# A change to a kernel

A Trainium2 kernel in Tile for eight cores. Each change is traced through the code before it is run; then its result is given, and at the end why.

## The reference

~~~python
import numpy as np
import jax
import jax.numpy as jnp
def _softmax(x, axis=-1):
    return jax.nn.softmax(x, axis=axis)
def _gelu(x):
    return jax.nn.gelu(x, approximate=True)
def _silu(x):
    return jax.nn.silu(x)
def _sigmoid(x):
    return jax.nn.sigmoid(x)
def _layernorm(x, axis=-1, eps=1e-05):
    m = jnp.mean(x, axis=axis, keepdims=True)
    v = jnp.var(x, axis=axis, keepdims=True)
    return (x - m) / jnp.sqrt(v + eps)
def _scatter_add(tgt, idx, src, axis=0):
    return tgt.at[idx].add(src)
def _segment_sum(src, seg, n):
    return jax.ops.segment_sum(src, seg, n)
kernel_name = 'mk_adj_resnorm_d1_adj_r2_d9d0b1'
def setup_float32(seed: int=0):
    np.random.seed(seed)
    _w = jnp.asarray
    def _rec_inputs():
        import jax
        import jax.numpy as jnp
        _gk = jax.random.key(0)
        x = -0.0005207 + 1.001 * jax.random.normal(jax.random.fold_in(_gk, 1), (8192, 128), jnp.float32)
        _a = jax.random.bernoulli(jax.random.fold_in(_gk, 2), 0.000488281, (8192, 8192))
        _a = jnp.logical_or(_a, jnp.swapaxes(_a, -1, -2))
        _a = jnp.logical_or(_a, jnp.eye(8192, dtype=bool))
        _af = _a.astype(jnp.float32)
        adj = _af
        return (x, adj)
    x, adj = _rec_inputs()
    def _L0_gnn_setup():
        import jax, jax.numpy as jnp
        import numpy as np
        NEG_INF = -9000000000000000.0
        NEG_SLOPE = 0.2
        key = jax.random.key(0)
        k1, k2, k3, k4 = jax.random.split(key, 4)
        N, d_in, d_out = (4096, 128, 128)
        x = jax.random.normal(k1, (N, d_in), dtype=jnp.float32)
        adj = jax.random.randint(k2, (N, N), 0, 2).astype(jnp.float32)
        W = jax.random.normal(k3, (d_in, d_out), dtype=jnp.float32) * (1.0 / np.sqrt(d_in))
        a = jax.random.normal(k4, (2 * d_out,), dtype=jnp.float32) * (1.0 / np.sqrt(2 * d_out))
        return {'x': x, 'adj': adj, 'W': W, 'a': a}
    _L0_gnn_all = _L0_gnn_setup()
    _L0_gnn_in = {k: v for k, v in _L0_gnn_all.items() if k in ('W', 'a')}
    del _L0_gnn_all
    return {'x': x, 'adj': adj, 'L0_gnn_W': _L0_gnn_in['W'], 'L0_gnn_a': _L0_gnn_in['a']}
def reference_float32(x, adj, L0_gnn_W, L0_gnn_a):
    import jax
    import jax.numpy as jnp
    def _L0_gnn_ref(x, adj, W, a):
        import jax, jax.numpy as jnp
        import numpy as np
        NEG_INF = -9000000000000000.0
        NEG_SLOPE = 0.2
        d_out = W.shape[1]
        Wh = x @ W
        e_src = Wh @ a[:d_out]
        e_dst = Wh @ a[d_out:]
        e = jax.nn.leaky_relu(e_src[:, None] + e_dst[None, :], NEG_SLOPE)
        N = Wh.shape[0]
        mask = (adj > 0) | jnp.eye(N, dtype=bool)
        e = jnp.where(mask, e, NEG_INF)
        alpha = jax.nn.softmax(e, axis=1)
        h = alpha @ Wh
        return h
    x = _layernorm(x + _L0_gnn_ref(x, adj, L0_gnn_W, L0_gnn_a), axis=-1)
    return x
_drawn_inputs = setup_float32
def setup_float32(seed=0):
    import zlib
    import numpy as np
    out = dict(_drawn_inputs(seed))
    spreads = {}
    factors = {}
    for name, (base, spread) in spreads.items():
        noise = np.random.default_rng([zlib.crc32(name.encode()), seed]).standard_normal(out[name].shape)
        drawn = base * np.exp(spread * noise) if base else spread * noise
        out[name] = jnp.asarray(drawn.astype(out[name].dtype))
    for name, factor in factors.items():
        out[name] = (out[name] * factor).astype(out[name].dtype)
    return out
def setup_inputs():
    return {k: jnp.asarray(v).astype(jnp.bfloat16) for k, v in setup_float32(0).items()}
def reference(**inputs):
    out = reference_float32(**{k: v.astype(jnp.float32) for k, v in inputs.items()})
    return jax.tree.map(lambda v: v.astype(jnp.bfloat16), out)
~~~

## The kernel

This version passes the check below.

~~~python
from concourse import bass, mybir
from concourse.libnrt import PhysicalAddress, get_dma_mask_from_physical, logical_to_physical_core_id
BF = mybir.dt.bfloat16
F32 = mybir.dt.float32
Alu = mybir.AluOpType
Act = mybir.ActivationFunctionType
AX = mybir.AxisListType
ENG = mybir.EngineType
D = 128
R = 1024
RT = R // 128
U = 32
NP = 4
PC = 2
NO = RT // PC
LIM = 40.0
LOGK = -40.0
TCLIP = 100.0
SMIN = -LIM - 0.625
def input_shard_spec():
    return {"adj": (("core_a", "core_b", "hbm"), None), "x": (("core_a", "core_b", "hbm"), None)}
def kernel(tc, ins, outs):
    nc = tc.nc
    x, adj, W, a = ins["x"], ins["adj"], ins["L0_gnn_W"], ins["L0_gnn_a"]
    out = outs[0]
    SYNC = mybir.DependencyInfo(mybir.DependencyClass.Sync, mybir.DependencyReason.DATA)
    LAG = 4
    order, nb = [], 0
    for c in range(16):
        order.append((0, c))
        if c not in (4, 7, 10, 13):
            order.append((1, nb))
            nb += 1
    order += [(1, c) for c in range(nb, 16)]
    batches = [[u, u + 1] for u in range(0, 32, 2)]
    POOL_UNITS = {1, 4, 6, 9, 11, 14, 16, 18, 21, 23, 25}
    NBUF = 13
    with (
        tc.sbuf_pool(name="const", bufs=1) as cp,
        tc.sbuf_pool(name="adjp", bufs=NBUF) as ap_,
        tc.sbuf_pool(name="work", bufs=3) as wp,
        tc.psum_pool(name="psum", bufs=1) as pp,
        tc.manual_schedule(),
    ):
        def const(name, shape, dtype=F32):
            return cp.tile(shape, dtype, name=name)
        x_own = const("x_own", [128, RT, D], BF)
        w_sb = const("w_sb", [128, D], BF)
        a_sb = const("a_sb", [128, 2, D], BF)
        ident = const("ident", [128, 128], BF)
        ident_f = const("ident_f", [128, 128])
        zero = const("zero", [128, 512], BF)
        eps = const("eps", [128, 1])
        ones = const("ones", [128, 1], BF)
        smin = const("smin", [128, 2])
        logk = const("logk", [128, 1])
        prod = const("prod", [128, 2, D])
        wa = const("wa", [128, 2])
        wa4 = const("wa4", [128, 4], BF)
        wlo = const("wlo", [128, 2])
        wsb = const("wsb", [128, 2, 128], BF)
        wmean = const("wmean", [128, 1])
        wc = const("wc", [128, D], BF)
        xT = [const(f"xT{al}", [128, 2, 64, 4], BF) for al in range(2)]
        xTn = [xT[n // 4][:].rearrange("d h q t -> d (h q t)")[:, n % 4 * 128:n % 4 * 128 + 128] for n in range(RT)]
        xTo = [xT[al][:].rearrange("d h q t -> d t (h q)") for al in range(2)]
        xw_own = [const(f"xw_own{k}", [128, 2, D], BF) for k in range(NP)]
        xw = const("xw", [128, NP, 8, 2, D], BF)
        c_own = const("c_own", [128, RT])
        bt = const("bt", [128, 8, 2, RT])
        b_col, tcol = bt[:, :, 0, :], bt[:, :, 1, :]
        bt_own = const("bt_own", [128, 2, RT])
        bo, t_own = bt_own[:, 0, :], bt_own[:, 1, :]
        s_own = const("s_own", [128, RT])
        ts0 = const("ts0", [128, RT, 4])
        rb = const("rb", [128, 2, 2, 256], BF)
        adjd = const("adjd", [128, RT], BF)
        ro = const("ro", [128, RT])
        wo = const("wo", [128, RT])
        nod = const("nod", [128, RT])
        dfix = const("dfix", [128, RT])
        dg = const("dg", [128, RT, 128], BF)
        rec = const("rec", [128, D + 1])
        every = const("every", [128, 8, RT, D], BF)
        y_all = const("y_all", [128, RT, D], BF)
        xc = const("xc", [128, RT, D])
        xs = const("xs", [128, RT])
        xm = const("xm", [128, RT])
        zs = const("zs", [128, RT, 2, 64])
        v = const("v", [128, RT, D])
        s_cl = [zs[:, 0:4].rearrange("p t h q -> p (t h q)"), v[:, 0:4].rearrange("p t d -> p (t d)")]
        vj = const("vj", [128, PC, D], BF)
        ss = const("ss", [128, RT])
        tclip = const("tclip", [128, RT])
        sq = const("sq", [128, 8, RT])
        okp = const("okp", [128, 1])
        okb = const("okb", [128, 1], BF)
        cnt = const("cnt", [1, 1], mybir.dt.int32)
        rstd = const("rstd", [128, RT])
        rs = const("rs", [128, RT])
        nc.sync.dma_start(out=x_own[:].rearrange("p (a t) d -> p a t d", a=2), in_=x[:, :].rearrange("(a p t) d -> p a t d", a=2, t=4))
        nc.scalar.dma_start(out=w_sb[:], in_=W[:, :])
        nc.sync.dma_start(out=a_sb[:], in_=a[:].rearrange("(o k d) -> o k d", o=1, k=2).to_broadcast([128, 2, D]))
        adj_v = adj[:, :].rearrange("(a p t) (r k j) -> p a t k r j", a=2, t=4, r=8, k=NP)
        adj_t = []
        def load_adj(after=None, part=None):
            u = len(adj_t) - (part == 1)
            if part != 1:
                adj_t.append(ap_.tile([128, 4, 2, 256], BF, name="at"))
            at = adj_t[u]
            al, c = order[u]
            k, r = c // 4, c % 4 * 2
            i = slice(0, 2) if part is None else slice(part, part + 1)
            ld = nc.sync.dma_start(out=at[:, :, i], in_=adj_v[:, al, :, k, r:r + 2, :][:, :, i])
            if after is not None:
                tc.add_manual_dep(ld.ins, after.ins.name, SYNC, reason="behind the exchange")
        for _ in range(2):
            load_adj()
        load_adj(part=0)
        pid = nc.sync.partition_id()
        nc.gpsimd.memset(ident[:], 1.0)
        nc.gpsimd.affine_select(out=ident[:], in_=ident[:], pattern=[[-1, 128]], compare_op=Alu.is_equal,
                                fill=0.0, base=0, channel_multiplier=1)
        nc.vector.memset(zero[:], 0.0)
        nc.vector.memset(logk[:], LOGK)
        nc.vector.memset(smin[:, 0:1], -SMIN)
        nc.vector.memset(smin[:, 1:2], LOGK - 0.8 * SMIN)
        nc.vector.memset(eps[:], 1e-5)
        nc.vector.memset(ones[:], 1.0)
        nc.vector.tensor_copy(ident_f[:], ident[:])
        y_every = nc.dram_tensor("y_every", [128, 8, RT * D], BF)
        ccm = tc.collective(replica_groups=[list(range(8))], shared_outs=[bt[:], xw[:], every[:], y_every[:]], sems=2 + NP + NO)
        cc = ccm.__enter__()
        PT = [pp.tile([128, 2, 1024], BF, name=f"pt{i}") for i in range(3)]
        def pt_bf(i):
            return PT[i % 3][:].rearrange("p h (e t q) -> p h e t q", e=4, t=4)
        def pt_f32(i):
            return PT[i % 3][:].bitcast(F32)
        zT = [pp.tile([128, 512], F32, name=f"zT{al}") for al in range(2)]
        sc = zT[1][:, 256:256 + RT * 4].rearrange("p (n k) -> p n k", k=4)
        for _ in range(6):
            nc.tensor.matmul(zT[1][:, :], zero[:, 0:128], zero[:], start=True, stop=True)
        nc.vector.tensor_tensor(prod[:], a_sb[:], w_sb[:].rearrange("p (o d) -> p o d", o=1).to_broadcast([128, 2, D]),
                                Alu.mult)
        nc.vector.tensor_reduce(out=wa[:], in_=prod[:], axis=AX.X, op=Alu.add)
        ptx = [PT[h][:].rearrange("p a (k r) -> p a k r", r=128) for h in range(2)]
        for h in range(2):
            for k in range(4):
                nc.tensor.transpose(ptx[h][:, 0, k, :], x_own[:, h * 4 + k, :], ident[:])
        nc.scalar.activation(vj[:, 0, :], w_sb[:], Act.Copy, accum_out=wmean[:])
        nc.vector.tensor_copy(xTo[0], ptx[0][:, 0, 0:4])
        nc.scalar.copy(xTo[1], ptx[1][:, 0, 0:4])
        nc.gpsimd.tensor_copy(wa4[:, 0:2], wa[:])
        nc.gpsimd.tensor_tensor(wlo[:], wa[:], wa4[:, 0:2], Alu.subtract)
        nc.gpsimd.tensor_copy(wa4[:, 2:4], wlo[:])
        nc.scalar.mul(wmean[:], wmean[:], -1.0 / D)
        nc.scalar.activation(wc[:], w_sb[:], Act.Identity, bias=wmean[:])
        for n in range(RT):
            nc.tensor.matmul(sc[:, n, :], xTn[n], wa4[:], start=True, stop=True)
        for k in range(2):
            nc.vector.tensor_scalar(wsb[:, k, :], zero[:, 0:128], wa4[:, 2 * k:2 * k + 1], None, Alu.add)
        nc.vector.tensor_copy(ts0[:], sc)
        t_inst = nc.vector.tensor_tensor(t_own, ts0[:, :, 1], ts0[:, :, 3], Alu.add)
        nc.vector.tensor_scalar(tclip[:], t_own, TCLIP, -TCLIP, Alu.min, Alu.max)
        nc.scalar.activation(bo, tclip[:], Act.Exp, bias=logk[:], scale=0.8)
        nc.scalar.activation(c_own[:], tclip[:], Act.Exp, scale=0.2)
        pw = pt_f32(0).rearrange("p a (n d) -> p a n d", d=D)
        sbc = [zT[0][:], pt_f32(2)[:, 0, :]]
        def pw_of(n):
            return zT[1][:, n * 128:(n + 1) * 128] if n < 2 else pw[:, n // 4, n % 4, :]
        def mm_xw(n):
            nc.tensor.matmul(pw_of(n), xTn[n], wc[:], start=True, stop=True)
        mm_xw(0)
        mm_xw(1)
        for al in range(2):
            for h in range(2):
                for k in range(2):
                    nc.tensor.matmul(sbc[al][:, h * 256:(h + 1) * 256], wsb[:, k, :],
                                     xT[al][:, h].rearrange("d q t -> d t q"),
                                     start=k == 0, stop=k == 1)
        for n in range(2, RT):
            mm_xw(n)
        def evac_xw(k, engine):
            c = c_own[:, 2 * k:2 * k + 2]
            if k == 1:
                pass
            elif engine is nc.vector:
                nc.vector.tensor_copy(xw_own[k][:, :, D - 1], c)
            else:
                nc.scalar.copy(xw_own[k][:, :, D - 1], c)
            for e in range(2):
                n = 2 * k + e
                src, dst = pw_of(n)[:, 0:D - 1], xw_own[k][:, e, 0:D - 1]
                if engine is nc.vector:
                    last = nc.vector.tensor_scalar(dst, src, c[:, e:e + 1], None, Alu.mult)
                else:
                    last = nc.scalar.activation(dst, src, Act.Copy, scale=c[:, e:e + 1])
            return last
        nc.scalar.activation(s_cl[0], sbc[0], Act.Relu, bias=smin[:, 0:1])
        e_inst = evac_xw(0, nc.vector)
        nc.vector.tensor_scalar(s_cl[1], sbc[1], SMIN, None, Alu.max)
        inc = cc.remote_dma_broadcast_einops(
            bt[:].rearrange("p r i n -> p r (i n)"), bt_own[:].rearrange("p i n -> p (i n)"), remote_sem=cc.sems[0],
            repeat="R p f -> S p R f")
        def send_xw(k):
            inc = cc.remote_dma_broadcast_einops(
                xw[:, k].rearrange("p r e d -> p r (e d)"), xw_own[k][:].rearrange("p n d -> p (n d)"),
                remote_sem=cc.sems[1 + k], repeat="R p f -> S p R f")
            cc.wait_inc(cc.sems[1 + k], inc, acquire=[xw[:, k]])
        send_xw(0)
        cc.wait_inc(cc.sems[0], inc, acquire=[bt[:]])
        for al in range(2):
            rba = rb[:, al].rearrange("p h f -> p (h f)")
            nc.scalar.activation(rba, s_cl[al], Act.Exp, bias=(smin[:, 1:2], logk[:])[al], scale=-0.8)
        for k in range(1, NP):
            evac_xw(k, nc.scalar)
        nc.gpsimd.tensor_copy(rec[:, 0:D - 1], ident_f[:, 0:D - 1])
        nc.gpsimd.tensor_scalar(rec[:, D - 1:D], ident_f[:, D - 1:D], 1.0, None, Alu.subtract)
        nc.gpsimd.tensor_copy(rec[:, D:D + 1], ident_f[:, D - 1:D])
        def scores():
            nc.vector.tensor_tensor(s_own[:], ts0[:, :, 0], ts0[:, :, 2], Alu.add)
            nc.vector.tensor_scalar(wo[:], s_own[:], SMIN, None, Alu.max)
        def diagonal():
            nc.vector.tensor_scalar(nod[:], adjd[:], 0.0, None, Alu.is_le)
            nc.vector.tensor_tensor(wo[:], bo, ro[:], Alu.max)
            nc.vector.tensor_tensor(dfix[:], wo[:], nod[:], Alu.mult)
        def in_range():
            nc.vector.tensor_tensor(sq[:], tcol, tcol, Alu.mult)
            nc.vector.tensor_scalar(sq[:], sq[:], LIM * LIM, None, Alu.is_le)
            nc.vector.tensor_reduce(out=okp[:], in_=sq[:], axis=AX.XY, op=Alu.min)
            nc.vector.tensor_copy(okb[:], okp[:])
        def diag_matrix(n):
            nc.scalar.activation(dg[:, n, :], ident[:], Act.Copy, scale=dfix[:, n:n + 1])
        def row_sum(t):
            nc.scalar.activation(xc[:, t, :], x_own[:, t, :], Act.Copy, accum_out=xs[:, t:t + 1])
        def center(t):
            nc.scalar.activation(xc[:, t, :], x_own[:, t, :], Act.Identity, bias=xm[:, t:t + 1])
        vjobs = {2: scores, 6: diagonal, 12: in_range}
        sjobs = {3: [lambda: [row_sum(t) for t in range(3)]],
                 4: [lambda: nc.scalar.activation(ro[:], wo[:], Act.Exp, bias=logk[:], scale=-0.8), lambda: [row_sum(t) for t in range(3, 5)]],
                 5: [lambda: [row_sum(t) for t in range(5, 8)]],
                 6: [lambda: nc.scalar.mul(xm[:], xs[:], -1.0 / D), lambda: [center(t) for t in range(2)]],
                 7: [lambda: [diag_matrix(n) for n in range(4)]], 8: [lambda: [diag_matrix(n) for n in range(4, 8)]],
                 9: [lambda: [center(t) for t in range(2, 5)]], 10: [lambda: [center(t) for t in range(5, 8)]]}
        pts, pTs, gts = {}, {}, {}
        def tile_of(c, e):
            return c // 4, c % 4 * 2 + e // 2, e % 2
        def stage_tr(u):
            at = adj_t[u]
            pt = pt_bf(u + 1)
            for e in range(4):
                for t in range(4):
                    for h in range(2):
                        q = slice(h * 64, (h + 1) * 64)
                        nc.tensor.transpose(pt[:, h, e, t, :], at[q, t, e // 2, e % 2 * 128:e % 2 * 128 + 128], ident[q, q])
            pts[u] = pt
        def stage_g(u):
            al, c = order[u]
            if al:
                return
            gt = wp.tile([128, 2, 2, 4, 256], BF, name="gt", bufs=7)
            gts[c] = gt
            for e in range(4):
                k, r, e2 = tile_of(c, e)
                n = 2 * k + e2
                nc.vector.tensor_scalar(gt[:, :, :, e, :].rearrange("p a h f -> p (a h) f"),
                                        rb[:].rearrange("p a h f -> p (a h) f"), b_col[:, r, n:n + 1], None, Alu.max)
        def stage_ew(u):
            al, c = order[u]
            pT = wp.tile([128, 2, 4, 256], BF, name="pT", bufs=7)
            g = gts[c][:, al].rearrange("p h e r -> p (h e r)")
            f = lambda ap: ap.rearrange("p h e r -> p (h e r)")
            pin = pts[u].rearrange("p h e t q -> p (h e t q)")
            if u in POOL_UNITS:
                av = wp.tile([128, 2048], BF, name="av", bufs=2)
                nc.scalar.activation(av[:], pin, Act.Sign)
                last = nc.gpsimd.tensor_tensor(f(pT[:]), av[:], g, Alu.mult)
            else:
                last = nc.vector.tensor_tensor(f(pT[:]), pin, g, Alu.min)
            pTs[u] = pT
            return last
        done = [0, 0]
        def stage_mm(u, part=None):
            al, c = order[u]
            for e in range(4):
                k, r, e2 = tile_of(c, e)
                w = 256 if part is None else 128
                p = pTs[u][:, :, e, w * (part or 0):w * (part or 0) + w].rearrange("p h (t q) -> p t h q", q=64)
                nc.tensor.matmul(zT[al][:, 2 * w * (part or 0):2 * w * (part or 0) + 2 * w], xw[:, k, r, e2, :], p,
                                 start=(not done[al] and e == 0), stop=(part is not None or done[al] == (15, 13)[al] and e == 3), skip_group_check=part is not None)
            if part == 0:
                return
            done[al] += 1
            if done[al] == 12:
                for n in range(4 * al, 4 * al + 4):
                    h, q0 = n % 4 // 2, n % 2 * 32
                    z = zT[al][:].rearrange("d (t h q) -> d t h q", h=2, q=64)
                    nc.tensor.matmul(
                        z[:, :, h, q0:q0 + 32], xw_own[n // 2][:, n % 2, :], dg[:, n, :].rearrange("k (q t) -> k t q", t=4),
                        start=False, stop=False, skip_group_check=True)
        out_v = out[:, :].rearrange("(r a p t) d -> p a r t d", r=8, a=2, t=4)
        def evac_z(t0, n):
            al, f = t0 // 4, t0 % 4 * 128
            for i, copy in enumerate((nc.scalar.copy, nc.vector.tensor_copy)):
                t = t0 + i * n // 2
                c = f + i * n * 64
                copy(zs[:, t:t + n // 2].rearrange("p t h q -> p (t h q)"), zT[al][:, c:c + n * 64])
        def project(t0, n, slot):
            ph = pt_f32(slot).rearrange("p a (b d) -> p (a b) d", d=1024 // n)
            for k in range(n):
                nc.tensor.matmul(ph[:, k, 0:D + 1], zs[:, t0 + k, :, :].rearrange("p h q -> p (h q)"), rec[:], start=True, stop=True)
            return ph
        def residual(t0, n, ph):
            nc.vector.reciprocal(rs[:, t0:t0 + n], ph[:, :, D])
            for k in range(n):
                t = t0 + k
                nc.vector.scalar_tensor_tensor(v[:, t, :], ph[:, k, 0:D], rs[:, t:t + 1], xc[:, t, :], Alu.mult, Alu.add)
                nc.scalar.activation(vj[:, k % PC, :], v[:, t, :], Act.Square, accum_out=ss[:, t:t + 1])
            ts_ = slice(t0, t0 + n)
            nc.scalar.activation(rstd[:, ts_], ss[:, ts_], Act.Sqrt, bias=eps[:], scale=1.0 / D)
        def finish(t0, n, engine):
            ts_ = slice(t0, t0 + n)
            nc.vector.reciprocal(rstd[:, ts_], rstd[:, ts_])
            for t in range(t0, t0 + n):
                engine.tensor_scalar(y_all[:, t, :], v[:, t, :], rstd[:, t:t + 1], None, Alu.mult)
        def to_rank0(cs):
            for arm in tc.SwitchCoreId([ENG.Pool, ENG.SP]):
                rank = arm.logical % 8
                first = arm.logical - rank
                node = arm.node_id_4
                dst = logical_to_physical_core_id(first, node)
                for c in cs:
                    ts_ = slice(c * PC, (c + 1) * PC)
                    al, t0 = c * PC // 4, c * PC % 4
                    sem = cc.sems[1 + NP + c]
                    if rank:
                        pa = PhysicalAddress.from_phys(dst, node_id=node)
                        cc.remote_dma(every[:, rank, ts_, :], y_all[:, ts_, :], remote_sem=sem, pid=pa.pnc, routing_id=pa.rid,
                                      dma_engine_mask=get_dma_mask_from_physical(int(arm) % 128, dst))
                    else:
                        inc = sum(bin(get_dma_mask_from_physical(logical_to_physical_core_id(first + r, node), dst)).count("1")
                                  for r in range(1, 8))
                        cc.wait_inc(sem, inc, acquire=[every[:, 1:8, ts_, :]])
                        nc.sync.dma_start(out=out_v[:, al, 0, t0:t0 + PC, :], in_=y_all[:, ts_, :])
                        nc.sync.dma_start(out=out_v[:, al, 1:8, t0:t0 + PC, :], in_=every[:, 1:8, ts_, :])
        load_adj(after=t_inst, part=1)
        done_units = []
        sched = {}
        for b, us in enumerate(batches):
            for u in us:
                sched.setdefault(b + (1 if u not in POOL_UNITS else 3), []).append(u)
        stage_g(0)
        stage_g(1)
        for b in range(len(batches) + 1):
            us = batches[b] if b < len(batches) else []
            for u in us:
                stage_tr(u)
                if b == 0:
                    for _ in range((3, 9)[u]):
                        nc.tensor.matmul(zT[1][:], zero[:, 0:128], zero[:], start=True, stop=True)
            ew = sorted(us, key=lambda u: u not in POOL_UNITS)
            for u in ew:
                if u not in POOL_UNITS:
                    stage_ew(u)
            for u in ew:
                if u in POOL_UNITS:
                    stage_ew(u)
            if b in vjobs:
                vjobs[b]()
            for u in batches[b + 1] if b + 1 < len(batches) else []:
                stage_g(u)
            if b in (0, 4, 7):
                if b == 0:
                    nc.vector.tensor_copy(xw_own[1][:, :, D - 1], c_own[:, 2:4])
                send_xw({0: 1, 4: 2, 7: 3}[b])
            while len(adj_t) < min(U, [8, 9, 12, 14, 16][b] if b < 5 else U, len(done_units) + 2 + NBUF):
                load_adj()
            if b == 2:
                nc.sync.dma_start(
                    out=adjd[:], in_=adj[:, :].flatten()[bass.ds(pid * R, R, 8 * R + 1)].rearrange("(n p) -> p n", n=RT))
            done_units.extend(us)
            if b == 13:
                nc.scalar.activation(rs[:, 0:1], eps[:], Act.Sqrt)
            for job in sjobs.get(b, []):
                job()
            if us and us[-1] == U - 1:
                ph = project(0, 4, 0)
                cn = pt_f32(0)[0:1, 0, 200:201]
                nc.tensor.matmul(cn, okb[:], ones[:], start=True, stop=True)
                nc.vector.tensor_copy(cnt[:], cn)
                residual(0, 4, ph)
            for u in sched.get(b, []):
                if u < U - 2:
                    stage_mm(u)
                if done[0] == 16 and u == 26:
                    evac_z(0, 4)
        last = [U - 2, U - 1]
        for u in last:
            stage_mm(u, 0)
        evac_z(4, 2)
        for u in last:
            stage_mm(u, 1)
        ph2 = project(4, 2, 1)
        finish(0, 4, nc.gpsimd)
        to_rank0([0, 1])
        residual(4, 2, ph2)
        evac_z(6, 2)
        ph3 = project(6, 2, 2)
        finish(4, 2, nc.vector)
        to_rank0([2])
        residual(6, 2, ph3)
        finish(6, 2, nc.vector)
        to_rank0([3])
        safe = nc.values_load(cnt[0:1, 0:1], min_val=0, max_val=128)
        with tc.If(safe < 128):
            def flat(dtype):
                at = ap_.tile([128, 4, 2, 256], BF, name="at")
                return at[:].rearrange("p t r c -> p (t r c)").bitcast(dtype)[:, 0:1024]
            small = const("small", [128, 16])
            mx = const("mx", [128, 8])
            t_row = nc.dram_tensor("t_row", [8 * R], F32)
            for r in range(8):
                nc.gpsimd.dma_start(out=t_row[r * R:(r + 1) * R].rearrange("(n p) -> p n", p=128), in_=tcol[:, r, :])
            def chunk(n, ch):
                at, tr, pen = flat(BF), flat(F32), flat(F32)
                nc.gpsimd.dma_start(out=at, in_=adj[n * 128:(n + 1) * 128, ch * R:(ch + 1) * R])
                nc.gpsimd.dma_start(out=tr, in_=t_row[ch * R:(ch + 1) * R].rearrange("(o c) -> o c", o=1).to_broadcast([128, R]))
                nc.vector.tensor_scalar(pen, at, 0.0, -1e30, Alu.is_le, Alu.mult)
                return tr, pen
            def lrelu(dst, src):
                nc.vector.scalar_tensor_tensor(dst, src, 0.2, src, Alu.mult, Alu.max)
            for n in range(RT):
                s, t = s_own[:, n:n + 1], t_own[:, n:n + 1]
                neg_m, wd, u0, u1 = (small[:, i:i + 1] for i in range(4))
                for ch in range(8):
                    tr, pen = chunk(n, ch)
                    nc.vector.tensor_tensor(pen, pen, tr, Alu.add)
                    nc.vector.tensor_reduce(out=mx[:, ch:ch + 1], in_=pen, axis=AX.X, op=Alu.max)
                nc.vector.tensor_reduce(out=u0, in_=mx[:], axis=AX.X, op=Alu.max)
                nc.vector.tensor_tensor(u0, u0, t, Alu.max)
                nc.vector.tensor_tensor(u0, u0, s, Alu.add)
                lrelu(u1, u0)
                nc.vector.tensor_scalar(neg_m, u1, -1.0, None, Alu.mult)
                zf = zT[0]
                for ch in range(8):
                    tr, pen = chunk(n, ch)
                    z, l, p = flat(F32), flat(F32), flat(BF)
                    nc.vector.tensor_scalar(z, tr, s, None, Alu.add)
                    lrelu(l, z)
                    nc.vector.tensor_scalar(z, tr, TCLIP, -TCLIP, Alu.min, Alu.max)
                    nc.vector.scalar_tensor_tensor(l, z, -0.2, l, Alu.mult, Alu.add)
                    nc.vector.tensor_tensor(l, l, pen, Alu.add)
                    nc.scalar.activation(p, l, Act.Exp, bias=neg_m)
                    pt = PT[ch % 3][:].rearrange("p a (i r) -> p a i r", r=128)
                    for i in range(RT):
                        nc.tensor.transpose(pt[:, 0, i, :], p[:, i * 128:(i + 1) * 128], ident[:])
                    pTf = flat(BF)
                    nc.vector.tensor_copy(pTf, pt[:, 0].rearrange("p i r -> p (i r)"))
                    for i in range(RT):
                        nc.tensor.matmul(zf[:, 0:D], pTf[:, i * 128:(i + 1) * 128], xw[:, i // 2, ch, i % 2, :],
                                         start=ch == 0 and i == 0, stop=False)
                nc.vector.tensor_tensor(u0, s, t, Alu.add)
                lrelu(u1, u0)
                nc.vector.scalar_tensor_tensor(u1, tclip[:, n:n + 1], -0.2, u1, Alu.mult, Alu.add)
                nc.scalar.activation(wd, u1, Act.Exp, bias=neg_m)
                nc.vector.tensor_tensor(wd, wd, nod[:, n:n + 1], Alu.mult)
                nc.vector.tensor_scalar(dg[:, n, :], ident[:], wd, None, Alu.mult)
                nc.tensor.matmul(zf[:, 0:D], dg[:, n, :], xw_own[n // 2][:, n % 2, :], start=False, stop=True)
                h, xr = flat(F32)[:, 0:D], flat(BF)[:, 0:D]
                nc.gpsimd.dma_start(out=xr, in_=x[n * 128:(n + 1) * 128, :])
                nc.vector.reciprocal(u0, zf[:, D - 1:D])
                nc.vector.tensor_scalar(h[:, 0:D - 1], zf[:, 0:D - 1], u0, None, Alu.mult)
                nc.vector.tensor_reduce(out=u1, in_=h[:, 0:D - 1], axis=AX.X, op=Alu.add)
                nc.vector.tensor_scalar(h[:, D - 1:D], u1, -1.0, None, Alu.mult)
                nc.vector.tensor_tensor(h, h, xr, Alu.add)
                nc.vector.tensor_reduce(out=u0, in_=h, axis=AX.X, op=Alu.add)
                nc.vector.tensor_scalar(u0, u0, -1.0 / D, None, Alu.mult)
                nc.vector.tensor_scalar(h, h, u0, None, Alu.add)
                sqh = flat(F32)[:, 0:D]
                nc.vector.tensor_tensor(sqh, h, h, Alu.mult)
                nc.vector.tensor_reduce(out=u0, in_=sqh, axis=AX.X, op=Alu.add)
                nc.scalar.activation(u1, u0, Act.Sqrt, bias=eps[:], scale=1.0 / D)
                nc.vector.reciprocal(u0, u1)
                nc.vector.tensor_scalar(y_all[:, n, :], h, u0, None, Alu.mult)
            inc = cc.remote_dma_broadcast_einops(
                y_every[:], y_all[:].rearrange("p n d -> p (n d)"), remote_sem=cc.sems[1 + NP + NO], repeat="R p f -> S p R f")
            cc.wait_inc(cc.sems[1 + NP + NO], inc, acquire=[y_every[:]])
            nc.gpsimd.dma_start(out=out[:, :].rearrange("(r n p) d -> p r n d", r=8, p=128),
                              in_=y_every[:].rearrange("p r (n d) -> p r n d", n=RT))
        ccm.__exit__(None, None, None)
~~~

## The check

Each version is built for the chip and then run in the instruction-level simulator with its race detector on. The run must end, and the outputs must be finite and agree with the reference within bounds. A version can fail by a data race, a semaphore race, a deadlock, NaN or inf, wrong values, a read of memory that it has not written, or a refusal by the build. The simulator fills memory that was never written with NaN and refuses most reads of bytes that still belong to an earlier tile. Tile gives a tile its slot at its first write; tiles of one tag take their slots in the order in which the code first writes them, while other ready work may be reordered; a deadlock over slots is found when the kernel is built. The race detector takes semaphore waits and drains, with what follows from them, as order. Queue order serves between TensorE's matmuls and transposes, except in the row-tile case below; on another engine it does not order a compute instruction's write after an earlier compute instruction's read, whatever the distance. It also counts as data races, when nothing orders them, two engines on one PSUM bank and 32-partition quadrant, reads included; two matmuls from different row tiles of one tiling mode into one bank and quadrant; and two Pool instructions in which different Q7 cores both read or both write the same 16 partitions, the cores being counted from each operand's start partition. A wait on an engine's compute instruction covers its earlier compute instructions. Most reads of SBUF or PSUM bytes last written under another tensor's name are refused, padding included.

## Change 1, to the kernel above

~~~diff
--- before.py
+++ after.py
@@ -32,8 +32,8 @@
             order.append((1, nb))
             nb += 1
     order += [(1, c) for c in range(nb, 16)]
-    batches = [[u, u + 1] for u in range(0, 32, 2)]
-    POOL_UNITS = {1, 4, 6, 9, 11, 14, 16, 18, 21, 23, 25}
+    batches = [[0, 1], [2, 3], [4, 5]] + [[u, u + 1, u + 2] for u in range(6, 30, 3)] + [[30, 31]]
+    POOL_UNITS = {1, 4, 6, 9, 12, 15, 18, 21, 25}
     NBUF = 13
     with (
         tc.sbuf_pool(name="const", bufs=1) as cp,
@@ -235,13 +235,12 @@
             nc.scalar.activation(xc[:, t, :], x_own[:, t, :], Act.Copy, accum_out=xs[:, t:t + 1])
         def center(t):
             nc.scalar.activation(xc[:, t, :], x_own[:, t, :], Act.Identity, bias=xm[:, t:t + 1])
-        vjobs = {2: scores, 6: diagonal, 12: in_range}
-        sjobs = {3: [lambda: [row_sum(t) for t in range(3)]],
-                 4: [lambda: nc.scalar.activation(ro[:], wo[:], Act.Exp, bias=logk[:], scale=-0.8), lambda: [row_sum(t) for t in range(3, 5)]],
-                 5: [lambda: [row_sum(t) for t in range(5, 8)]],
-                 6: [lambda: nc.scalar.mul(xm[:], xs[:], -1.0 / D), lambda: [center(t) for t in range(2)]],
-                 7: [lambda: [diag_matrix(n) for n in range(4)]], 8: [lambda: [diag_matrix(n) for n in range(4, 8)]],
-                 9: [lambda: [center(t) for t in range(2, 5)]], 10: [lambda: [center(t) for t in range(5, 8)]]}
+        vjobs = {2: scores, 5: diagonal, 9: in_range}
+        sjobs = {3: [lambda: [row_sum(t) for t in range(4)]],
+                 4: [lambda: nc.scalar.activation(ro[:], wo[:], Act.Exp, bias=logk[:], scale=-0.8), lambda: [row_sum(t) for t in range(4, 8)]],
+                 5: [lambda: nc.scalar.mul(xm[:], xs[:], -1.0 / D), lambda: [center(t) for t in range(3)]],
+                 6: [lambda: [diag_matrix(n) for n in range(4)]], 7: [lambda: [diag_matrix(n) for n in range(4, 8)]],
+                 8: [lambda: [center(t) for t in range(3, 8)]]}
         pts, pTs, gts = {}, {}, {}
         def tile_of(c, e):
             return c // 4, c % 4 * 2 + e // 2, e % 2
@@ -345,10 +344,11 @@
                         nc.sync.dma_start(out=out_v[:, al, 1:8, t0:t0 + PC, :], in_=every[:, 1:8, ts_, :])
         load_adj(after=t_inst, part=1)
         done_units = []
+        U1 = max(u for u in range(U) if order[u][0] == 0)
         sched = {}
         for b, us in enumerate(batches):
             for u in us:
-                sched.setdefault(b + (1 if u not in POOL_UNITS else 3), []).append(u)
+                sched.setdefault(b + (1 if u not in POOL_UNITS else 2), []).append(u)
         stage_g(0)
         stage_g(1)
         for b in range(len(batches) + 1):
@@ -369,17 +369,17 @@
                 vjobs[b]()
             for u in batches[b + 1] if b + 1 < len(batches) else []:
                 stage_g(u)
-            if b in (0, 4, 7):
+            if b in (0, 3, 5):
                 if b == 0:
                     nc.vector.tensor_copy(xw_own[1][:, :, D - 1], c_own[:, 2:4])
-                send_xw({0: 1, 4: 2, 7: 3}[b])
-            while len(adj_t) < min(U, [8, 9, 12, 14, 16][b] if b < 5 else U, len(done_units) + 2 + NBUF):
+                send_xw({0: 1, 3: 2, 5: 3}[b])
+            while len(adj_t) < min(U, [8, 9, 12, 15, 18][b] if b < 5 else U, len(done_units) + len(us) + NBUF):
                 load_adj()
             if b == 2:
                 nc.sync.dma_start(
                     out=adjd[:], in_=adj[:, :].flatten()[bass.ds(pid * R, R, 8 * R + 1)].rearrange("(n p) -> p n", n=RT))
             done_units.extend(us)
-            if b == 13:
+            if b == 9:
                 nc.scalar.activation(rs[:, 0:1], eps[:], Act.Sqrt)
             for job in sjobs.get(b, []):
                 job()
@@ -392,7 +392,7 @@
             for u in sched.get(b, []):
                 if u < U - 2:
                     stage_mm(u)
-                if done[0] == 16 and u == 26:
+                if done[0] == 16 and u == U1:
                     evac_z(0, 4)
         last = [U - 2, U - 1]
         for u in last:
~~~

### Trace

1. The diff, hunk by hunk.
   - `batches`: three pairs, eight triples (6..29), then `[30, 31]`. `POOL_UNITS` becomes nine units. Touches the order of PT slots and the tags `at`, `gt`, `pT`, `av`.
   - `vjobs`/`sjobs`: new batch numbers. Touches `wo`, `ro`, `adjd`, `dfix`, `dg`, `xs`, `xm`, `xc`, `okb`.
   - `U1`, and a pool lag of 2 instead of 3 in `sched`.
   - `send_xw` at b = 0, 3, 5. Touches `cc.sems[1+k]` and `xw[:, k]`.
   - `load_adj` caps, with `len(us)` in place of 2.
   - The Sqrt preload moves to b = 9, and the evacuation triggers on `u == U1`.

2. The unit table. `order` gives u0=(0,0), u1=(1,0), 2=(0,1), 3=(1,1), 4=(0,2), 5=(1,2), 6=(0,3), 7=(1,3), 8=(0,4), 9=(0,5), 10=(1,4), 11=(0,6), 12=(1,5), 13=(0,7), 14=(0,8), 15=(1,6), 16=(0,9), 17=(1,7), 18=(0,10), 19=(0,11), 20=(1,8), 21=(0,12), 22=(1,9), 23=(0,13), 24=(0,14), 25=(1,10), 26=(0,15), 27=(1,11), 28..31=(1,12..15). So `U1` is 26, equal to the old constant. There are 12 batches: b3=[6,7,8] through b10=[27,28,29], and b11=[30,31]. The loop runs b = 0..12.

3. `sched` by hand: 1:[0]; 2:[1,2,3]; 3:[5]; 4:[4,7,8]; 5:[6,10,11]; 6:[9,13,14]; 7:[12,16,17]; 8:[15,19,20]; 9:[18,22,23]; 10:[21,24,26]; 11:[25,27,28,29]; 12:[30,31]. The last list is skipped by `if u < U - 2` and handled by the `part` calls. Every key is at most 12, so no unit is lost and each runs once.

4. Does any matmul read a `pT` that no `stage_ew` has written? Each unit's key is at least one more than its batch, and `stage_ew` runs in its own batch. Closed.

5. The `pT` tag has `bufs=7`. Is seven enough with triples? First writes go non-pool first: 0,1 | 2,3 | 5,4 | 7,8,6 | 10,11,9 | 13,14,12 | 16,17,15 | 19,20,18 | 22,23,21 | 24,26,25 | 27,28,29 | 30,31. Tiles written through batch b, minus matmuls emitted before it, are: b2: 6-1=5; b3: 9-4=5; b4: 12-5=7; b5: 15-8=7; b6: 18-11=7; b7: 21-14=7; b8: 24-17=7; b9: 27-20=7; b10: 30-23=7; b11: 32-26=6. That is exactly full, never 8.

6. Strict rotation is tested too, each tile taking the slot of the one seven earlier. In b4 the last write (u9) follows u5, matmul at b3. b5 follows 4, 7, 8 (b4). b6 follows 6, 10, 11 (b5). b7 follows 9, 13, 14 (b6). b8 follows 12, 16, 17. b9 follows 15, 19, 20. b10 follows 18, 22, 23. b11 follows 21, 24. Each matmul lies in an earlier batch's tail, so it precedes this batch's transposes on PE, and the elementwise work it depends on is older. No cycle forms. With the old lag of 3 the count would have reached 8; the lag of 2 keeps it at 7.

7. The `gt` tag, also 7: under strict rotation tile c needs tile c-7 released, whose last reader is the `stage_ew` of (1, c-7). `stage_g` for batch b+1 is emitted after the elementwise work of b.
   - c=7 (u13) is emitted at b4 and needs u1 (b0).
   - c=10 and 11, emitted at b6, need u7 (b3) and u10 (b4).
   - c=12 and 13, emitted at b7, need u12 (b5) and u15 (b6).
   - c=14 and 15, emitted at b8, need u17 (b6) and u20 (b7).
   All are earlier. For c=13, under strict rotation, VectorE waits on Pool's u15; that needs the Sign, u15's transposes, an older `gt`, and a `pT` slot freed by u6's matmul at b5. None follows the waiting instruction.

8. `av`, two buffers: at most one pool unit per batch, ScalarE writes and Pool reads. Closed.

9. PT banks: `pt_bf(u + 1)` takes slot (u+1)%3, so one triple fills all three. Does a transpose overwrite an unread slot? The previous user of u's slot is u-3. For b3, u6, u7, u8 follow u3 (b1), u4 and u5 (b2). For b4, u9..11 follow b3's units. `stage_ew` of those is emitted earlier, so Tile sees and orders the write after the read. Units 30 and 31 take slots 1 and 2. `project(0, 4, 0)` at b11 takes slot 0, last used by u29, whose `stage_ew` ran in b10. Closed.

10. `at`, 13 buffers. At the `while`, the transposes of `us` are already emitted, so consumed units number `len(done_units) + len(us)`; the bound never exceeds that plus 13. Lengths: b0 8, b1 9, b2 12, b3 15, b4 18, b5 28 (12+3+13), b6 31, b7 32. Highest unit needed next: b3 u8 < 12, b4 u11 < 15, b5 u14 < 18, b6 u17 < 28. At b5 the last load, 27, reuses the slot of 14, transposed in b5. Closed.

11. `send_xw`: reads of `xw[:, k]` must follow their `acquire`. k=2 first needs c=8, u14, matmul at b6, against a send at b3. k=3 first needs c=12, u21, at b10, against a send at b5. k=1 is sent at b0, first used by u8 at b4. `xw_own[2]` and `[3]` are evacuated before the loop. Each semaphore `1+k` still has one sender set and one wait. All cores run the same stream, so a wait needs only sends emitted no later on peers.

12. Jobs. `scores` (b2) writes `wo`. Exp into `ro` (b4, sjob) reads it. `diagonal` (b5, vjob) reads `ro` and `adjd`, loaded at b2, then overwrites `wo`. `diag_matrix` runs at b6 and b7. Row sums 0..3 at b3 and 4..7 at b4 precede the `xm` scale at b5; centers 0..2 at b5 and 3..7 at b8 cover all eight. `in_range` at b9 precedes the `cn` matmul at b11. Closed.

13. Accumulation flags. al=0 order: 0, 2, 4, 8, 6, 11, 9, 13, 14, 16, 19, 18 (twelfth, b9), 23, 21, 24, 26. The diagonal matmul after the twelfth finds `dg[0..3]` from b6. Unit 26 is the sixteenth, with `done[0] == 15` giving `stop`; then `evac_z(0, 4)` at b10, before `project` at b11. al=1: ten done before b11, then 25, 27 (twelfth, diagonal with `dg[4..7]`), 28, 29 with `done[1] == 13`, so `stop`. Units 30 and 31 follow in parts. `start` falls on u0 and u1, each first in its bank. Does a warm-up on `zT[1]` clear a sum? Those stay in b0, before u1's matmul at b2.

14. Pool membership and values: `Sign` times g equals `min(adj, g)` when g is at most 1. The `rb` part is at most exp(-40 + 32.5) and b at most exp(-8) in range, so a different set changes no result materially. The mult on Pool reads SBUF `av` and `gt` only, so the Trainium skill's PSUM rule for GpSimd is kept.

15. The Sqrt into `rs[:, 0:1]` at b9 is overwritten by `reciprocal` in `residual` at b11, a tracked write after write. The last Sign (u25) is emitted earlier in b9.

16. Weighing: the riskiest access is the first write of `pT` at full occupancy of seven. `setdefault(b + (1 if u not in POOL_UNITS else 2), [])` closes it, since every slot's previous matmul is emitted a batch earlier. No fault is found; the forecast is a pass.

Verdict before the run: it passes the check (chance of passing: 88 in 100).

### Result

The version passed the check.

## Why change 1 passed

A near version gave wrong values:

~~~text
AssertionError: relative error 9.610998e-01 > 2e-2
assert 0.9610997878200402 < 0.02
~~~

From that version to this one:

~~~diff
--- before.py
+++ after.py
@@ -34,5 +34,5 @@
     order += [(1, c) for c in range(nb, 16)]
     batches = [[0, 1], [2, 3], [4, 5]] + [[u, u + 1, u + 2] for u in range(6, 30, 3)] + [[30, 31]]
-    POOL_UNITS = {1, 4, 6, 9, 12, 15, 18, 21, 24}
+    POOL_UNITS = {1, 4, 6, 9, 12, 15, 18, 21, 25}
     NBUF = 13
     with (
~~~

The easiest thing to break is the one-shot evacuation of `zT[0]`, guarded by `if done[0] == 16 and u == U1:` with `U1` = 26. It fires only if unit 26 is the sixteenth al=0 unit to reach `stage_mm`. This rule comes from the code.

Here unit 24 is not in `POOL_UNITS`, so it takes lag 1: key 10 holds `[21, 24, 26]`, and 26 raises `done[0]` from 15 to 16. Unit 25, which waits until key 11, is al=1 and does not enter that count. `evac_z(0, 4)` is then emitted at b=10, ahead of `project(0, 4, 0)` at b=11.

The near version has 24 in the set instead. The pool lag of 2 moves it to key 11, so at unit 26 `done[0]` is only 15. When 24 makes it 16, `u == U1` is false, and `evac_z(0, 4)` is never emitted. `project` at b=11 then reads `zs[:, 0:4]`, whose last write is the Relu into `s_cl[0]`, a view of the same tile: `zs[:, 0:4].rearrange("p t h q -> p (t h q)")`. Those bytes are written and finite, so the run ends with `relative error 9.610998e-01 > 2e-2`, not with NaN or a refused read.

On a chip. No chip run of this version is shown, and a pass in the simulator leaves that open.

The trace in hindsight. Step 13 decided it: its al=0 order ends 23, 21, 24, 26, so "Unit 26 is the sixteenth" and `evac_z(0, 4)` lands at b10.

False: step 7, "a `pT` slot freed by u6's matmul at b5". Under step 6's rotation u15 is the eighteenth `pT` tile and follows the eleventh, u11; u16 takes u6's slot. Both matmuls are at b5, so the conclusion stands.

Also false in step 7: the last reader of a `gt` tile is not always the al=1 unit. Pool units are emitted last within a batch, so for c=2 and c=3 the al=0 units u4 and u6 read after u5 and u7. They are still in b2 and b3, before the writes at b5 and b6 that reuse those slots.

False in step 11: "k=3 first needs c=12, u21, at b10". Unit 23 is c=13, which is also k=3, and with lag 1 its matmul is at b9, ahead of u21's. The send at b5 still precedes it.

Step 16 calls the `pT` occupancy the riskiest place; the near version shows it was the count at unit 26. The pass settles the doubts about the seven `pT` and `gt` buffers under this build.

To carry over. When regrouping units or moving one between lags, replay the emission order and check that a trigger pairing a count with a fixed unit, such as `done[0] == 16 and u == U1`, can still fire before its result is read. Check too what earlier data an aliased destination would hold if it does not.
